# A change to a kernel

A Trainium2 kernel in Tile for eight cores. Each change is traced through the code before it is run; then its result is given, and at the end why.

## The inputs

From the reference program:

~~~python
kernel_name = 'mk_flamingo_gated_d1_seqx_r4_3d3011'
~~~

The reference program's inputs, by name, type and shape, before any split over the cores:

~~~text
x: bfloat16 [4, 512, 512]
ctx_1024: bfloat16 [4, 512, 256]
g_xattn: bfloat16 [1]
g_ffn: bfloat16 [1]
L0_xattn_in_proj_w: bfloat16 [512, 256]
L0_xattn_conv_w: bfloat16 [512, 4]
L0_xattn_conv_b: bfloat16 [512]
L0_xattn_x_proj_w: bfloat16 [48, 512]
L0_xattn_dt_proj_w: bfloat16 [512, 16]
L0_xattn_dt_proj_b: bfloat16 [512]
L0_xattn_A_log: bfloat16 [512, 16]
L0_xattn_D: bfloat16 [512]
L0_ffn_Wr: bfloat16 [32, 512]
L0_ffn_U: bfloat16 [32, 512, 16]
L0_ffn_V: bfloat16 [32, 16, 512]
L0_ffn_attr: bfloat16 [32, 32]
L0_ffn_Wa: bfloat16 [1, 32]
~~~

## The kernel

This version passes the check below.

~~~python
import functools
from types import SimpleNamespace
from concourse import bass, mybir
from concourse.libnrt import (
    TRN2_NUM_CORES_PER_NODE,
    PhysicalAddress,
    get_dma_mask_from_physical,
    logical_to_physical_core_id,
)
from concourse.masks import make_identity
from concourse.kernels.custom_comms.operand import DstId, remote_transfer
F32 = mybir.dt.float32
BF = mybir.dt.bfloat16
ALU = mybir.AluOpType
AF = mybir.ActivationFunctionType
NODE = TRN2_NUM_CORES_PER_NODE
L = 512
NCH = 3
OFF = (0, 256, 384)
WID = (256, 128, 128)
TBS = (128, 64, 64)
N = 16
NH = 4
def input_shard_spec():
    b = ("core_a", "core_b")
    return {
        "x": (b, None, None),
        "ctx_1024": (b, None, None),
        "L0_xattn_dt_proj_w": ("hbm", None),
        "L0_xattn_dt_proj_b": ("hbm",),
        "L0_xattn_A_log": ("hbm", None),
        "L0_xattn_D": ("hbm",),
    }
def _engines(mask, k):
    out, m = 0, 0
    for e in range(16):
        if mask >> e & 1 and m < k:
            out |= 1 << e
            m += 1
    assert m == k, (mask, k)
    return out
@functools.cache
def _plan(node_id_4):
    phys_of = [logical_to_physical_core_id(lg, node_id_4, trn_type="TRN2") for lg in range(NODE)]
    progs = {}
    for lg, ps in enumerate(phys_of):
        base = lg - lg % 8
        rank = lg % 8
        me, mate, root = ps, phys_of[base + (rank ^ 1)], phys_of[base]
        m_mate = get_dma_mask_from_physical(ps, mate)
        e_mate = _engines(m_mate, 8)
        e_self = _engines(get_dma_mask_from_physical(ps, ps) & ~e_mate, 8)
        e_root = _engines(get_dma_mask_from_physical(ps, root), 8)
        progs[ps] = (rank, (me, e_self), (mate, e_mate), (root, e_root))
    return tuple(progs[ph] for ph in range(NODE))
def kernel(tc, ins, outs):
    engines = {mybir.EngineType.PE, mybir.EngineType.Activation, mybir.EngineType.DVE,
               mybir.EngineType.Pool, mybir.EngineType.SP}
    with (
        tc.sbuf_pool(name="const", bufs=1) as cp,
        tc.sbuf_pool(name="work", bufs=6) as wp,
        tc.sbuf_pool(name="small", bufs=2) as sp,
        tc.psum_pool(name="psA", bufs=2) as psA,
        tc.psum_pool(name="psB", bufs=3) as psB,
        tc.psum_pool(name="psY", bufs=1) as psY,
        tc.manual_schedule(engines=engines),
    ):
        _emit(tc, ins, outs[0], cp, wp, sp, psA, psB, psY)
def _emit(tc, ins, out, cp, wp, sp, psA, psB, psY):
    nc = tc.nc
    V, S, G, T, SY = nc.vector, nc.scalar, nc.gpsimd, nc.tensor, nc.sync
    x, ctx = ins["x"], ins["ctx_1024"]
    P = "L0_xattn_"
    n_arms = NODE if _plan(0) == _plan(1) else 4 * NODE
    U32 = mybir.dt.uint32
    def cst(shape, dt, name):
        return cp.tile(shape, dt, name=name)
    def pa(shape, dt=F32):
        return psA.tile(shape, dt, name="pa")
    def pbt(shape, dt=F32):
        return psB.tile(shape, dt, name="pb")
    ctx_s = cst([128, 4, 256], BF, "ctx_s")
    w_s = cst([128, 4, 256], BF, "w_s")
    xp_s = cst([48, 512], BF, "xp_s")
    cw_s = cst([128, 4, 4], BF, "cw_s")
    cb_s = cst([128, 4], BF, "cb_s")
    dtw_s = cst([128, 2, 16], BF, "dtw_s")
    dtb_s = cst([128, 2], BF, "dtb_s")
    al_s = cst([128, 2, 16], BF, "al_s")
    D_s = cst([128, 2], BF, "D_s")
    gx_s = cst([128, 2], BF, "gx_s")
    xz_s = cst([128, 2, 512], BF, "xz_s")
    xr_s = cst([128, NCH, 512], BF, "xr_s")
    U_s = cst([128, 4, 512], BF, "U_s")
    Uc = cst([128, 4, 512], BF, "Uc")
    V_s = cst([128, 4, 512], BF, "V_s")
    wr_s = cst([32, 512], BF, "wr_s")
    at_s = cst([32, 32], BF, "at_s")
    wa_s = cst([32, 1], BF, "wa_s")
    scr = nc.dram_tensor("c_rows", [N, L], BF)
    scrB = nc.dram_tensor("b_diag", [128, 4 * 64 * N], BF)
    S.dma_start(out=w_s[:], in_=ins[P + "in_proj_w"][:, :].rearrange("(t p) d -> p t d", p=128))
    SY.dma_start(out=ctx_s[:], in_=ctx[0].rearrange("(t p) d -> p t d", p=128))
    S.dma_start(out=cw_s[:], in_=ins[P + "conv_w"][:, :].rearrange("(t p) k -> p t k", p=128))
    SY.dma_start(out=xp_s[:], in_=ins[P + "x_proj_w"][:, :])
    SY.dma_start(out=dtw_s[:], in_=ins[P + "dt_proj_w"][:, :].rearrange("(t p) k -> p t k", p=128))
    SY.dma_start(out=cb_s[:], in_=ins[P + "conv_b"][:].rearrange("(t p) -> p t", p=128))
    SY.dma_start(out=dtb_s[:], in_=ins[P + "dt_proj_b"][:].rearrange("(t p) -> p t", p=128))
    SY.dma_start(out=al_s[:], in_=ins[P + "A_log"][:, :].rearrange("(t p) k -> p t k", p=128))
    SY.dma_start(out=D_s[:], in_=ins[P + "D"][:].rearrange("(t p) -> p t", p=128))
    warm = cst([128, 512], BF, "warm")
    V.memset(warm[:].bitcast(U32), 0)
    hs = SY.partition_id() % 2
    for t in range(2):
        SY.dma_start(out=xz_s[:, t, :], in_=x[0, bass.ds(hs * 256 + t * 128, 128), :])
    scrB_v = scrB[:, :].rearrange("p (a f) -> p a f", a=8)
    SY.dma_start(out=scrB_v[:, 1:4:2], in_=warm[:].unsqueeze(1).broadcast_to([128, 2, 512]))
    SY.dma_start(out=scrB_v[:, 4:8], in_=warm[:].unsqueeze(1).broadcast_to([128, 4, 512]))
    SY.dma_start(out=wr_s[:], in_=ins["L0_ffn_Wr"][:, :])
    SY.dma_start(out=at_s[:], in_=ins["L0_ffn_attr"][:, :])
    SY.dma_start(out=wa_s[:], in_=ins["L0_ffn_Wa"][:, :].rearrange("o a -> a o"))
    for c in range(NCH):
        SY.dma_start(out=xr_s[:TBS[c], c, :], in_=x[0, bass.ds(hs * TBS[c] + OFF[c], TBS[c]), :])
    Uv = ins["L0_ffn_U"][:, :, :].rearrange("s (t p) r -> p t s r", p=128)
    def load_u(t):
        SY.dma_start(out=U_s[:, t, :].rearrange("p (s r) -> p s r", r=16), in_=Uv[:, t])
    for t in range(4):
        load_u(t)
    def perm_u(t):
        G.tensor_copy(Uc[:, t, :].rearrange("p (r s) -> p r s", s=32), U_s[:, t, :].rearrange("p (s r) -> p r s", r=16))
    ident = cst([128, 128], BF, "ident")
    make_identity(nc, ident[:])
    G.dma_start(out=gx_s[:, 0:1], in_=ins["g_xattn"][:].unsqueeze(0).broadcast_to([128, 1]))
    G.dma_start(out=gx_s[:, 1:2], in_=ins["g_ffn"][:].unsqueeze(0).broadcast_to([128, 1]))
    S.preload_act_table_set("silu_and_others")
    pw = pbt([128, 512])
    for i in range(7):
        T.matmul(pw[:], warm[:, 0:128], warm[:], start=True, stop=True)
    idS = cst([128, 64], BF, "idS")
    G.tensor_tensor(idS[:], ident[:, 0:64], ident[:, 64:128], ALU.add)
    idN = cst([128, 64, NH], BF, "idN")
    G.tensor_copy(idN[:], idS[:].unsqueeze(2).broadcast_to([128, 64, NH]))
    mhalf = cst([128, 2], F32, "mhalf")
    V.memset(mhalf[:], -0.5)
    mone = cst([128, 1], F32, "mone")
    V.memset(mone[:], -1.0)
    eps = cst([128, 1], F32, "eps")
    V.memset(eps[:], 1e-5)
    ncmean = cst([128, 128], BF, "ncmean")
    V.memset(ncmean[:], -1.0 / 512)
    xin = cst([128, 4, 3 + L], BF, "xin")
    V.memset(xin[:, :, 0:3], 0.0)
    Wrc = cst([128, 4, 33], BF, "Wrc")
    V.memset(Wrc[:, :, 32:33], -1.0 / 512)
    big = cst([128, 2], F32, "big")
    V.memset(big[:], 1.0e30)
    hv = V.partition_id() % 2
    hg = G.partition_id() % 2
    Gt0 = cst([128, 8, 512], BF, "Gt0")
    Gt1 = cst([128, 4, 512], BF, "Gt1")
    Gt2 = cst([128, 4, 512], BF, "Gt2")
    Gt = [Gt0[:], Gt1[:], Gt2[:]]
    ctxT = cst([128, 2, 512], BF, "ctxT")
    wT = cst([128, 2, 512], BF, "wT")
    xpT = cst([128, 4, 48], BF, "xpT")
    dtT = cst([16, 2, 128], BF, "dtT")
    W2T = cst([128, 4, 256], BF, "W2T")
    cwf = cst([128, 4, 4], F32, "cwf")
    cbf = cst([128, 4], F32, "cbf")
    cdg = cst([128, 4, 4, 128], BF, "cdg")
    dtbf = cst([128, 2], F32, "dtbf")
    Df = cst([128, 2], F32, "Df")
    tg = cst([128, 2], F32, "tg")
    u = cst([128, 4, L], BF, "u")
    uo = cst([128, 2, L], BF, "uo")
    sz = cst([128, 2, L], BF, "sz")
    xd = cst([N, L], BF, "xd")
    BT = cst([128, 4, N], BF, "BT")
    dgB = cst([128, 4, 2, 64, 8], BF, "dgB")
    dgH = cst([128, 4, 64, NH], BF, "dgH")
    dgG = cst([128, 2, 64, NH], BF, "dgG")
    nA = cst([128, 2, N], F32, "nA")
    delta = cst([128, 2, L], F32, "delta")
    duP = cst([128, 2, 4, 256], BF, "duP")
    G.memset(duP[:].rearrange("p a b c -> p (a b c)").bitcast(U32), 0)
    duT = cst([128, 2, 2, 4, 128], BF, "duT")
    Cb = cst([128, N, L], BF, "Cb")
    mn = cst([128, 2, L], F32, "mn")
    Ddg = cst([128, 2, 128], BF, "Ddg")
    def tr_w(eh):
        q = pa([128, 2, 256], BF)
        for t in range(2):
            for d in range(2):
                T.transpose(q[:, d, t * 128:(t + 1) * 128], w_s[:, 2 * eh + t, d * 128:(d + 1) * 128], ident[:])
        V.tensor_copy(wT[:, :, eh * 256:(eh + 1) * 256], q[:])
    for d in range(2):
        q = pbt([128, 512], BF)
        for t in range(4):
            T.transpose(q[:, t * 128:(t + 1) * 128], ctx_s[:, t, d * 128:(d + 1) * 128], ident[:])
        S.copy(ctxT[:, d, :], q[:])
    tr_w(0)
    G.tensor_copy(cwf[:, 1:4], cw_s[:, 1:4])
    V.tensor_copy(cwf[:, 0:1], cw_s[:, 0:1])
    def mk_cdg(e):
        eng = V if e < 1 else G
        for k in range(4):
            eng.tensor_scalar(cdg[:, e, k, :], ident[:], cwf[:, e, k:k + 1], 1.0, ALU.mult, ALU.mult)
    def in_proj(e):
        q = pbt([128, 512])
        for d in range(2):
            T.matmul(q[:], wT[:, d, e * 128:(e + 1) * 128], ctxT[:, d, :], start=d == 0, stop=d == 1)
        if e == 0:
            S.copy(xin[:, e, 3:], q[:])
        else:
            V.tensor_copy(xin[:, e, 3:], q[:])
    def conv(e):
        q = pbt([128, 512])
        for k in range(4):
            T.matmul(q[:], cdg[:, e, k, :], xin[:, e, k:k + L], start=k == 0, stop=k == 3)
        S.activation(u[:, e, :], q[:], AF.Silu, bias=cbf[:, e:e + 1])
    mk_cdg(0)
    in_proj(0)
    tr_w(1)
    G.tensor_copy(cbf[:], cb_s[:])
    in_proj(1)
    mk_cdg(1)
    mk_cdg(2)
    mk_cdg(3)
    G.tensor_copy(dtbf[:], dtb_s[:])
    G.tensor_copy(Df[:], D_s[:])
    q = pa([128, 4, 48], BF)
    for e in range(4):
        T.transpose(q[:, e, :], xp_s[:, e * 128:(e + 1) * 128], ident[0:48, 0:48])
    S.copy(xpT[:], q[:])
    q = pa([16, 2, 128], BF)
    for e in range(2):
        T.transpose(q[:, e, :], dtw_s[:, e, :], ident[:])
    S.copy(dtT[:], q[:])
    st6 = cst([128, 2, 6], F32, "st6")
    mvz = cst([128, 2, 2], F32, "mvz")
    rz = cst([128, 2], F32, "rz")
    nmz = cst([128, 2], F32, "nmz")
    mrz = cst([128, 2], F32, "mrz")
    sg = cst([128, 2, L], BF, "sg")
    def z_stats(t):
        V.bn_stats(st6[:, t, :], xz_s[:, t, :])
        V.bn_aggr(mvz[:, t, :], st6[:, t, :])
    def z_rstd():
        V.tensor_scalar(rz[:], mvz[:, :, 1], 1e-5, None, ALU.add)
        G.tensor_tensor(rz[:], rz[:], mhalf[:], ALU.pow)
        G.tensor_tensor(mrz[:], mvz[:, :, 0], rz[:], ALU.mult)
        G.tensor_scalar(nmz[:], mrz[:], -1.0, 1.0, ALU.mult, ALU.mult)
    def z_silu(t):
        S.activation(sg[:, t, :], xz_s[:, t, :], AF.Silu, scale=rz[:, t:t + 1], bias=nmz[:, t:t + 1])
    def z_scale(t):
        G.tensor_scalar(sz[:, t, :], sg[:, t, :], tg[:, 0:1], 1.0, ALU.mult, ALU.mult)
    z_stats(0)
    z_stats(1)
    z_rstd()
    in_proj(2)
    conv(0)
    in_proj(3)
    for k in range(2):
        q = pa([128, 2, 256])
        for j in range(2):
            T.matmul(q[:, j, :], xp_s[0:16, (2 * k + j) * 128:(2 * k + j + 1) * 128],
                     dtT[:].rearrange("p a b -> p (a b)"), start=True, stop=True)
        V.tensor_copy(W2T[:, 2 * k:2 * k + 2], q[:])
    S.activation(tg[:], gx_s[:], AF.Tanh)
    z_silu(0)
    conv(1)
    for e in range(2):
        G.tensor_scalar(Ddg[:, e, :], ident[:], Df[:, e:e + 1], 1.0, ALU.mult, ALU.mult)
    conv(2)
    z_silu(1)
    conv(3)
    S.preload_act_table_set("natural_log_exp_and_others")
    pd = {}
    H = [slice(0, 256), slice(256, 512)]
    def dt_mm(e):
        pd[e] = pa([128, L])
        for k in range(3):
            T.matmul(pd[e][:], W2T[:, k, e * 128:(e + 1) * 128], u[:, k, :], start=k == 0, stop=False, skip_group_check=True)
    def dt_mm_last(e):
        for c in range(2):
            T.matmul(pd[e][:, H[c]], W2T[:, 3, e * 128:(e + 1) * 128], u[:, 3, H[c]], start=False, stop=True, skip_group_check=True)
    def sp_min(e, sl, eng=V):
        eng.tensor_scalar(mn[:, e, sl], pd[e][:, sl], dtbf[:, e:e + 1], 60.0, ALU.add, ALU.min)
    def sp_act(e, sl):
        S.activation(mn[:, e, sl], mn[:, e, sl], AF.Exp)
        S.activation(mn[:, e, sl], mn[:, e, sl], AF.Ln, bias=1.0)
    sixty = cst([128, 1], F32, "sixty")
    G.memset(sixty[:], 60.0)
    s_b = cst([128, 2], F32, "s_b")
    G.tensor_scalar(s_b[:], dtbf[:], -1.0, 60.0, ALU.mult, ALU.add)
    perm_u(0)
    def sp_relu(e, sl):
        S.activation(mn[:, e, sl], pd[e][:, sl], AF.Relu, scale=-1.0, bias=s_b[:, e:e + 1])
    def sp_act2(e, sl):
        S.activation(mn[:, e, sl], mn[:, e, sl], AF.Exp, scale=-1.0, bias=sixty[:])
        S.activation(mn[:, e, sl], mn[:, e, sl], AF.Ln, bias=1.0)
    def sp_max(e, sl):
        V.scalar_tensor_tensor(delta[:, e, sl], pd[e][:, sl], dtbf[:, e:e + 1], mn[:, e, sl], ALU.add, ALU.max)
    def mk_du(e, c, eng, hr):
        blk = slice(0, 4) if c is None else slice(2 * c, 2 * c + 2)
        sl = slice(0, L) if c is None else H[c]
        eng.tensor_tensor(
            duP[:, e, blk].rearrange("p i (q k) -> p i q k", k=64)[:, :, 0:4:3, :],
            delta[:, e, sl].rearrange("p (i h k) -> p i h k", h=2, k=64),
            u[:, bass.ds(hr * 2 + e, 1), sl].rearrange("p o (i h k) -> p (o i) h k", h=2, k=64), ALU.mult)
    qT = {}
    def tr_duT(e, c, al=pbt):
        qT[(e, c)] = q = al([128, 2, 2, 128], BF)
        for i in range(2):
            for h in range(2):
                T.transpose(q[:, h, i, :], duP[:, e, 2 * c + i, h * 128:(h + 1) * 128], ident[:])
    def cp_duT(e, c, eng):
        eng(duT[:, e, :, 2 * c:2 * c + 2], qT.pop((e, c))[:])
    def mk_dgH(c):
        for lb in range(2 * c, 2 * c + 2):
            V.tensor_tensor(dgH[:, lb], idN[:], BT[:, lb, 0:NH].unsqueeze(1).broadcast_to([128, 64, NH]), ALU.mult)
    def mk_dgG():
        for lb in range(2):
            G.tensor_tensor(dgG[:, lb], idN[:], BT[:, lb, NH:2 * NH].unsqueeze(1).broadcast_to([128, 64, NH]), ALU.mult)
    def diag(lb, n0, n1):
        if n1 <= NH:
            return dgH[:, lb, :, n0:n1]
        if n1 <= 2 * NH and lb < 2:
            return dgG[:, lb, :, n0 - NH:n1 - NH]
        return dgB[:, lb, n0 // 8, :, n0 % 8:n0 % 8 + n1 - n0]
    dt_mm(0)
    dt_mm_last(0)
    q = pbt([128, 4, N])
    for lb in range(4):
        for e in range(4):
            T.matmul(q[:, lb, :], u[:, e, lb * 128:(lb + 1) * 128], xpT[:, e, 16:32], start=e == 0, stop=e == 3)
    px16 = pbt([N, L])
    for e in range(4):
        T.matmul(px16[:], xpT[:, e, 32:48], u[:, e, :], start=e == 0, stop=e == 3)
    dt_mm(1)
    dt_mm_last(1)
    sp_min(0, H[0])
    sp_act(0, H[0])
    sp_min(0, H[1])
    V.tensor_copy(BT[:], q[:])
    for hf in range(2):
        SY.dma_start(
            out=bass.AP(tensor=scrB, offset=hf * 64 * 4 * 64 * N, ap=[[4 * 64 * N + 8, 64], [512, 8], [1, 8]]),
            in_=BT[hf * 64:(hf + 1) * 64].rearrange("p b (h n) -> p (b h) n", h=2))
    mk_dgH(0)
    S.activation(nA[:], al_s[:], AF.Exp)
    G.tensor_scalar(nA[:], nA[:], -1.0, 1.0, ALU.mult, ALU.mult)
    S.copy(xd[:], px16[:])
    sp_act(0, H[1])
    SY.dma_start(out=scr[:, :], in_=xd[:])
    def ld_diag(lb0, lb1, h):
        SY.dma_start(
            out=dgB[:, lb0:lb1, h].rearrange("p b l n -> p b (l n)"),
            in_=scrB[:, :].rearrange("p (b h f) -> p b h f", b=4, h=2)[:, lb0:lb1, h])
    def ld_c(n0, n1, sl):
        SY.dma_start(out=Cb[:, n0:n1, sl], in_=scr[n0:n1, sl].unsqueeze(0).broadcast_to([128, n1 - n0, sl.stop - sl.start]))
    ld_diag(0, 2, 1)
    ld_c(0, 4, H[0])
    ld_diag(2, 3, 1)
    ld_c(4, 8, H[0])
    ld_c(8, 12, slice(0, 384))
    ld_c(12, N, slice(0, 384))
    ld_diag(3, 4, 1)
    ld_diag(2, 4, 0)
    ld_c(0, 8, H[1])
    ld_c(8, N, slice(384, L))
    sp_max(0, H[0])
    mk_du(0, 0, V, hv)
    mk_dgH(1)
    G.tensor_copy(uo[:], u[:, bass.ds(hg * 2, 2), :])
    mk_dgG()
    for t in range(2):
        z_scale(t)
    for t in range(1, 4):
        perm_u(t)
    for j in range(4):
        SY.dma_start(out=V_s[j * 32:(j + 1) * 32], in_=ins["L0_ffn_V"][:, j::4, :])
    units = [(0, n, 2, 0, 256) for n in range(0, 8, 2)]
    units += [(0, n, 1, 0, 384) for n in range(8, N)]
    units += [(1, n, 2, 0, 256) for n in range(0, N, 2)]
    units += [(0, n, 4, 256, 384) for n in range(0, 8, 4)]
    units += [(1, n, 4, 256, 384) for n in range(0, N, 4)]
    units += [(e, n, 4, 384, 512) for e in range(2) for n in range(0, N, 4)]
    NU = len(units)
    pbs, dAs, hcs = {}, {}, {}
    a0 = cst([128, 2, 2, N], F32, "a0")
    a0h = cst([128, 2, 2, N], BF, "a0h")
    hA = [cst([128, 8 + 8 * e, 256], BF, f"hA{e}") for e in range(2)]
    hD = cst([128, 8, 384], BF, "hD")
    dC = cst([128, 8, 128], F32, "dC")
    fresh = set()
    hC = [[cdg[:].rearrange("p a b c -> p (a b) c"), xin[:].rearrange("p a b -> p (a b)")[:, 0:N * 128].rearrange("p (a b) -> p a b", a=N)],
          [cst([128, N, 128], BF, f"hC1{k}")[:] for k in range(2)]]
    dH = [cst([128, 2, 8, 128], F32, "dH0"), cst([128, 2, N, 128], F32, "dH1")]
    def hid(e, n0, n1, lo):
        if lo > 256 or (lo and (e or n0 < 8)):
            return hC[e][OFF.index(lo) - 1][:, n0:n1, :]
        if e == 0 and n0 >= 8:
            return hD[:, n0 - 8:n1 - 8, :]
        return hA[e][:, n0:n1, :]
    dn = cst([128, 2, 2, N], F32, "dn")
    def carry_dn(e):
        V.tensor_tensor(dn[:, e], nA[:, e, :].unsqueeze(1).broadcast_to([128, 2, N]),
                        delta[:, e, OFF[1]:L:128].unsqueeze(2).broadcast_to([128, 2, N]), ALU.mult)
    def carry_a(e):
        S.activation(a0[:, e], dn[:, e], AF.Exp)
    def carry(e, k, n0, n1):
        lo = 0 if k == 0 or (e == 0 and n0 >= 8) else OFF[1]
        V.tensor_tensor(a0h[:, e, k, n0:n1], a0[:, e, k, n0:n1], hid(e, n0, n1, lo)[:, :, OFF[k + 1] - 1 - lo], ALU.mult)
    def cut_at(e, *cols):
        st = cols[1] - cols[0] if len(cols) > 1 else 1
        S.copy(delta[:, e, cols[0]:cols[-1] + 1:st], big[:, 0:len(cols)])
        fresh.update((e, col) for col in cols)
    def b_mm(i):
        e, n, cnt, lo, hi = units[i]
        w = hi - lo
        pbs[i] = q = pbt([128, 512])
        qv = q[:, 0:cnt * w].rearrange("p (j l) -> p j l", j=cnt)
        if 10 <= i < NU - 4:
            T.matmul(q[:], ident[:], warm[:], start=True, stop=True, skip_group_check=True)
        for lb in range(lo // 128, hi // 128):
            for h in range(2):
                o = lb * 128 - lo + h * 64
                if cnt == 1:
                    T.matmul(q[:, o:o + 64], duT[:, e, h, lb, :], diag(lb, n, n + 1).rearrange("p l n -> p (l n)"), start=True, stop=True)
                else:
                    T.matmul(qv[:, :, o:o + 64], duT[:, e, h, lb, :], diag(lb, n, n + cnt).rearrange("p l n -> p n l"),
                             start=not lo or o == 0, stop=lo == 0, skip_group_check=True)
        if lo:
            T.matmul(qv[:, :, 0], ident[:], a0h[:, e, OFF.index(lo) - 1, n:n + cnt], start=False, stop=True, skip_group_check=True)
    def exps(i):
        e, n, cnt, lo, hi = units[i]
        if lo:
            return
        if cnt == 1:
            dAs[i] = d = wp.tile([128, 512], F32, name="dA", bufs=5)
            S.activation(d[:, 0:hi], delta[:, e, 0:hi], AF.Exp, scale=nA[:, e, n:n + 1])
        else:
            dAs[i] = d = wp.tile([128, 512], F32, name="dA", bufs=5)
            assert e == 0 or (1, 0) in fresh
            for j in range(2):
                S.activation(d[:, H[j]], delta[:, e, H[0]], AF.Exp, scale=nA[:, e, n + j:n + j + 1])
    def exps_hi(e, n):
        assert (e, 384) in fresh and (e == 0 or (e, 256) in fresh)
        S.activation(dH[e][:, :, n, :], delta[:, e, H[1]].rearrange("p (c l) -> p c l", c=2), AF.Exp, scale=nA[:, e, n:n + 1])
    def exps_c2(n):
        assert (0, 384) in fresh
        S.activation(dC[:, n - 8, :], delta[:, 0, OFF[2]:L], AF.Exp, scale=nA[:, 0, n:n + 1])
    def zero0(n):
        V.memset(dH[0][:, 0, n:n + 4, 0], 0.0)
        if n:
            fresh.add((0, 256))
    def scan(i):
        e, n, cnt, lo, hi = units[i]
        q = pbs.pop(i)
        w = hi - lo
        h = hid(e, n, n + cnt, lo).rearrange("p j l -> p (j l)")
        if lo == 0:
            d = dAs.pop(i)[:, 0:cnt * w]
        elif e == 0 and n >= 8:
            d = dC[:, n - 8:n - 4, :].rearrange("p j l -> p (j l)")
        else:
            assert (e, lo) in fresh or i == 20
            d = dH[e][:, OFF.index(lo) - 1, n:n + 4, :].rearrange("p j l -> p (j l)")
        for sl in H if (e == 0 and cnt == 2) or i == NU - 1 else [slice(0, cnt * w)]:
            V.tensor_tensor_scan(h[:, sl], d[:, sl], q[:, sl], 0.0, ALU.mult, ALU.add)
    def hcm(i):
        e, n, cnt, lo, hi = units[i]
        w = hi - lo
        hcs[i] = t = wp.tile([128, 512], BF, name="hc", bufs=6)
        t = t[:, 0:cnt * w].rearrange("p (j l) -> p j l", j=cnt)
        if i == NU - 1:
            for E, j in ((nc.gpsimd, 0), (nc.vector, 2)):
                E.tensor_tensor(t[:, j:j + 2], hid(e, n + j, n + j + 2, lo), Cb[:, n + j:n + j + 2, lo:hi], ALU.mult)
            return
        E = nc.vector if i in (19, 25, NU - 2) else nc.gpsimd
        E.tensor_tensor(t, hid(e, n, n + cnt, lo), Cb[:, n:n + cnt, lo:hi], ALU.mult)
    pys = {}
    left = {}
    def parts(i):
        e, n, cnt, lo, hi = units[i]
        return [(e, k) for k in range(NCH) if lo <= OFF[k] < hi]
    for i in range(NU):
        for ek in parts(i):
            left[ek] = left.get(ek, 0) + units[i][2]
    done_py = []
    def y_begin(e, c):
        if e == 0:
            t = psY.tile([128, L], F32, name="py0")
            T.matmul(t[:], Ddg[:, e, :], uo[:, e, :], start=True, stop=False, skip_group_check=True)
            for k in range(NCH):
                pys[(0, k)] = t[:, OFF[k]:OFF[k] + WID[k]]
            pys["all"] = t
        else:
            w = WID[c]
            t = psY.tile([128, w], F32, name="py1")
            T.matmul(t[:], Ddg[:, e, :], uo[:, e, OFF[c]:OFF[c] + w], start=True, stop=False, skip_group_check=True)
            pys[(e, c)] = t[:]
    def y_mm(i):
        e, n, cnt, lo, hi = units[i]
        w = hi - lo
        t = hcs.pop(i)
        ek = parts(i)
        for k in ek:
            if k not in pys:
                y_begin(*k)
            left[k] -= cnt
            if left[k] == 0:
                done_py.append(k)
        dst = pys["all"][:, lo:hi] if len(ek) > 1 else pys[ek[0]]
        for j in range(cnt):
            T.matmul(dst, ident[:], t[:, j * w:(j + 1) * w], start=False, stop=left[ek[0]] == 0 and j == cnt - 1, skip_group_check=True)
    y2 = [cst([128, 2, 2, TBS[c]], BF, f"y2_{c}") for c in range(NCH)]
    yr = [cst([128, 4, TBS[c]], BF, f"yr_{c}") for c in range(NCH)]
    yc = mn[:, 0, :]
    def y_cp(c):
        assert left[(0, c)] == 0
        S.copy(yc[:, OFF[c]:OFF[c] + WID[c]], pys[(0, c)])
    def y_end0(c):
        sl = slice(OFF[c], OFF[c] + WID[c])
        G.tensor_tensor(
            y2[c][:, :, 0, :], yc[:, sl].rearrange("p (b l) -> p b l", b=2),
            sz[:, 0, sl].rearrange("p (b l) -> p b l", b=2), ALU.mult)
    def y_end(e, c):
        assert left[(e, c)] == 0
        sl = slice(OFF[c], OFF[c] + WID[c])
        V.tensor_tensor(
            y2[c][:, :, e, :], pys[(e, c)].rearrange("p (b l) -> p b l", b=2),
            sz[:, e, sl].rearrange("p (b l) -> p b l", b=2), ALU.mult)
    WrT = cst([128, 4, 32], BF, "WrT")
    UM = cst([128, 512], BF, "UM")
    awb = cst([128, 32], F32, "awb")
    xrT = cst([128, NCH, 4, 128], BF, "xrT")
    def set_wr():
        q = pa([128, 4, 32], BF)
        for t in range(4):
            T.transpose(q[:, t, :], wr_s[:, t * 128:(t + 1) * 128], ident[0:32, 0:32])
        S.copy(WrT[:], q[:])
    def set_wrc():
        q = pa([128, 4, 32])
        for t in range(4):
            T.matmul(q[:, t, :], ident[:], WrT[:, t, :], start=True, stop=False)
            for k in range(4):
                T.matmul(q[:, t, :], ncmean[:], WrT[:, k, :], start=False, stop=k == 3)
        S.copy(Wrc[:, :, 0:32], q[:])
    um = {}
    def set_um(k):
        if k == 0:
            um["q"] = pa([128, 512])
        for t in range(2 * k, 2 * k + 2):
            T.matmul(um["q"][:], ncmean[:], Uc[:, t, :], start=t == 0, stop=t == 3)
        if k:
            S.copy(UM[:], um["q"][:])
    def set_uc(t):
        V.tensor_tensor(Uc[:, t, :], Uc[:, t, :], UM[:], ALU.add)
    atT = cst([32, 32], BF, "atT")
    def set_at():
        q = pa([32, 32], BF)
        T.transpose(q[:], at_s[:], ident[0:32, 0:32])
        S.copy(atT[:], q[:])
    def set_aw():
        q = pa([128, 32])
        T.matmul(q[:], wa_s[:].broadcast_to([32, 128]), atT[:], start=True, stop=True)
        S.activation(awb[:], q[:], AF.Exp, scale=-1.0)
        S.activation(awb[:], awb[:], AF.Ln, bias=1.0)
        S.activation(awb[:], awb[:], AF.Exp, scale=-1.0)
        G.tensor_scalar(awb[:], awb[:], 0.2, 1.0, ALU.mult, ALU.mult)
    def set_xrT(c):
        tp = TBS[c]
        q = pa([128, 4, 128], BF)
        for t in range(4):
            T.transpose(q[:, t, 0:tp], xr_s[:tp, c, t * 128:(t + 1) * 128], ident[:tp, :tp])
        S.copy(xrT[:, c, :, 0:tp], q[:, :, 0:tp])
    def own(c, sl):
        return Gt[c][:, 0, sl] if TBS[c] == 128 else Gt[c][0:64, 0, sl]
    def ffn(c):
        st = {}
        last = c == NCH - 1
        E = V if c else G
        al = pbt if last else pa
        tp = TBS[c]
        def s0a():
            st["ps"] = ps = al([128, 33])[:tp]
            for t in range(4):
                T.matmul(ps, xrT[:, c, t, 0:tp], Wrc[:, t, :], start=t == 0, stop=False, skip_group_check=True)
        def s0b():
            st["px"] = px = psY.tile([128, 512], F32, name="py0" if last else "px")[:tp]
            T.matmul(px, ident[:tp, :tp], xr_s[:tp, c, :], start=True, stop=False, skip_group_check=True)
        def s0c():
            if c:
                st["ph"] = al([128, 4, TBS[1]])
                hid_mm(xrT[:, c, :, 0:tp], True)
                return
            st["ph"] = pa([128, 512])
            for t in range(4):
                T.matmul(st["ph"], xrT[:, c, t, 0:tp], Uc[:, t, :], start=t == 0, stop=False, skip_group_check=True)
        def hid_mm(x, first):
            for m in range(4):
                for t in range(4):
                    T.matmul(st["ph"][:, m, :], Uc[:, t, m * 128:(m + 1) * 128], x[:, t, :],
                             start=first and m == t == 0, stop=not first and t == 3, skip_group_check=True)
        def s1():
            ps, ph = st["ps"], st["ph"]
            for t in range(4):
                T.matmul(ps, yr[c][:, t, :], Wrc[:, t, :], start=False, stop=t == 3, skip_group_check=True)
            if c == 1:
                s0b()
            px = st["px"]
            for t in range(4):
                T.matmul(px[:, t * 128:(t + 1) * 128], yr[c][:, t, :], ident[:], start=False, stop=t == 3, skip_group_check=True)
        def s1h():
            if c:
                hid_mm(yr[c], False)
                return
            for t in range(4):
                T.matmul(st["ph"], yr[c][:, t, :], Uc[:, t, :], start=False, stop=t == 3, skip_group_check=True)
        def tile(shape, dt, name, **kw):
            return sp.tile([128] + shape, dt, name=name, **kw)[:tp]
        def s2():
            nm = tile([1], F32, "nm")
            S.copy(nm, st["ps"][:, 32:33])
            if c != 1:
                s2d()
            sq = tile([512], BF, "sq", bufs=1)
            ssq = tile([1], F32, "ssq")
            S.activation(sq, st["px"], AF.Square, bias=nm, accum_out=ssq)
            st["r"] = r = tile([1], F32, "r")
            lv = tile([1], F32, "lv")
            S.activation(lv, ssq, AF.Ln, scale=1.0 / 512, bias=eps[:tp])
            S.activation(r, lv, AF.Exp, scale=-0.5)
            if c != 1:
                s2e()
        def s2d():
            st["m8"] = m8 = tile([8], F32, "m8")
            st["sd"] = sd = tile([32], F32, "sd")
            V.max(m8, st["ps"][:, 0:32])
            V.tensor_scalar(sd, st["ps"][:, 0:32], m8[:, 0:1], None, ALU.subtract)
        def s2e():
            sd, r = st["sd"], st["r"]
            st["ex"] = ex = tile([32], F32, "ex")
            st["Z"] = Z = tile([1], F32, "Z")
            S.activation(ex, sd, AF.Exp, scale=r, accum_out=Z)
            if c:
                s2b()
            st["rt"] = rt = tile([1], F32, "rt")
            S.activation(rt, r, AF.Copy, scale=tg[:tp, 1:2])
            if c:
                st["x1"] = x1 = tile([512], F32, "x1")
                S.copy(x1, st["px"])
        def s2b():
            if c:
                st["phs"] = phs = sp.tile([128, 4, TBS[1]], F32, name="phs1")
                S.copy(phs[:], st["ph"][:])
                return
            st["phs"] = phs = tile([512], BF, "phs", bufs=1)
            S.copy(phs, st["ph"])
        def s3():
            em = tile([32], BF if c else F32, "em")
            sm = tile([1], F32, "sm")
            V.scalar_tensor_tensor(em, st["ps"][:, 0:32], st["m8"][:, 1:2], st["ex"], ALU.is_ge, ALU.mult, accum_out=sm)
            st["sm"], st["em"] = sm, em
            if c:
                st["eT"] = q = pbt([128, TBS[1]])
                for m in range(4):
                    T.matmul(q[m * 32:(m + 1) * 32, :], em, ident[:tp, :tp], start=True, stop=True, skip_group_check=True, tile_position=(0, m * 32))
                s3b()
            else:
                k1()
                s3b()
                k2()
                k4()
                k5()
                emk = tile([32], F32, "emk")
                G.tensor_scalar(emk, em, st["num"], st["rr"], ALU.mult, ALU.mult)
                mk_w(emk)
        def s3b():
            jk = tile([32], F32, "jk")
            st["ga"] = ga = tile([1], F32, "ga")
            V.scalar_tensor_tensor(jk, st["em"], 1.0, awb[:tp], ALU.mult, ALU.mult, accum_out=ga)
        def mk_w(em):
            st["w"] = w = tile([512], BF, "w", bufs=1)
            G.tensor_tensor(
                w.rearrange("p (r s) -> p r s", s=32), st["phs"].rearrange("p (r s) -> p r s", s=32),
                em.unsqueeze(1).broadcast_to([tp, 16, 32]), ALU.mult)
        def s4a():
            if c:
                st["p1"] = q = pa([128, 512])[:tp]
                for t in range(4):
                    T.matmul(q[:, 0:256], yr[0][:, t, 0:tp], U_s[:, t, 0:256], start=True, stop=True)
            else:
                st["p1"] = q = pa([128, 4, 128], BF)
                for t in range(12):
                    T.transpose(q[:, t % 4, :], U_s[:, t % 4, 0:128], ident[:])
        def s4():
            if c:
                st["wv"] = wv = sp.tile([128, 4, TBS[1]], BF, name="wv1")
                for k in range(2):
                    V.tensor_tensor(wv[:, 2 * k:2 * k + 2, :], st["phs"][:, 2 * k:2 * k + 2, :],
                                    st["eT"].unsqueeze(1).broadcast_to([128, 2, TBS[1]]), ALU.mult)
                return
            q = st["p1"]
            for m in range(4):
                T.transpose(q[:, m, :], st["w"][:, m * 128:(m + 1) * 128], ident[:tp, :tp])
            st["wv"] = wv = sp.tile([128, 4, 128], BF, name="wv", bufs=1)[:, :, 0:tp]
            S.copy(wv, q)
        def k1():
            st["den"] = den = tile([1], F32, "den")
            V.tensor_scalar(den, st["Z"], 1e-8, st["sm"], ALU.mult, ALU.add)
        def k2():
            st["rd"] = rd = tile([1], F32, "rd")
            V.reciprocal(rd, st["den"])
        def k4():
            st["num"] = num = tile([1], F32, "num")
            E.tensor_scalar(num, st["den"], 0.9, st["ga"], ALU.mult, ALU.add)
        def k5():
            st["rr"] = rr = tile([1], F32, "rr")
            V.tensor_scalar(rr, st["rd"], st["rd"], st["rt"], ALU.mult, ALU.mult)
        def k6():
            st["k"] = k = tile([1], F32, "k")
            V.tensor_tensor(k, st["num"], st["rr"], ALU.mult)
        def s4b():
            wv = st["wv"]
            if last:
                st["pv"] = [(pbt([128, 256])[:tp], H[j]) for j in range(2)]
                for pv, sl in st["pv"]:
                    for m in range(4):
                        T.matmul(pv, wv[:, m, :], V_s[:, m, sl], start=m == 0, stop=m == 3)
            elif c:
                pv = st["p1"]
                for m in range(4):
                    T.matmul(pv, wv[:, m, :], V_s[:, m, :], start=m == 0, stop=m == 3)
                st["pv"] = [(pv, slice(0, 512))]
            else:
                for m in range(4):
                    T.matmul(st["px"], wv[:, m, :], V_s[:, m, :], start=False, stop=m == 3, skip_group_check=True)
        def s5():
            if c == 0:
                S.copy(own(c, slice(0, 512)), st["px"])
                return
            for pv, sl in st["pv"]:
                V.scalar_tensor_tensor(own(c, sl), pv, st["k"], st["x1"][:, sl], ALU.mult, ALU.add)
        return SimpleNamespace(**{f.__name__: f for f in (s0a, s0b, s0c, s1, s1h, s2, s2d, s2e, s2b, s3, s4a, s4, k1, k2, k4, k5, k6, s4b, s5)})
    with tc.collective(replica_groups=[list(range(8))], shared_outs=[t[:] for t in yr + [Gt0, Gt1, Gt2]], sems=2 * NCH + 1) as cc:
        def send(c):
            for arm in tc.SwitchCoreId([mybir.EngineType.Pool], n=n_arms):
                rank, me, mate, root = _plan(arm.node_id_4 & 1)[arm.pa.phys]
                h = rank % 2
                ts = []
                for (dst, eng), blk in ((me, h), (mate, 1 - h)):
                    pad = PhysicalAddress.from_phys(dst)
                    ts.append(remote_transfer(
                        dst_ids=[DstId(rid=pad.rid, pnc=pad.pnc)], dma_engine_mask=eng,
                        remote_sem=cc.sems[c].sem,
                        src=y2[c][:, blk, :, :], dst=yr[c][:, 2 * h:2 * h + 2, :]))
                cc.remote_dma_fused(ts)
        def recv(c):
            cc.wait_inc(cc.sems[c], 16, acquire=[yr[c][:]])
        def gather(c, parts):
            tp = TBS[c]
            for arm in tc.SwitchCoreId([mybir.EngineType.Pool, mybir.EngineType.SP], n=n_arms):
                rank, me, mate, root = _plan(arm.node_id_4 & 1)[arm.pa.phys]
                pad = PhysicalAddress.from_phys(root[0])
                if rank:
                    for sl, sem in parts:
                        cc.remote_dma_fused([remote_transfer(
                            dst_ids=[DstId(rid=pad.rid, pnc=pad.pnc)], dma_engine_mask=root[1],
                            remote_sem=cc.sems[sem].sem,
                            src=own(c, sl), dst=Gt[c][:, rank, sl] if tp == 128 else Gt[c][(rank % 2) * 64:(rank % 2) * 64 + 64, rank // 2, sl])])
                else:
                    for sl, sem in parts:
                        cc.wait_inc(cc.sems[sem], 56, acquire=[Gt[c][:, :, sl]])
                        if tp == 128:
                            for j in range(8):
                                SY.dma_start(out=out[j // 2, OFF[c] + j % 2 * 128:OFF[c] + j % 2 * 128 + 128, :], in_=Gt[c][:, j, :])
                        else:
                            SY.dma_start(out=out[:, OFF[c]:OFF[c] + 128, sl].rearrange("b p f -> p b f"), in_=Gt[c][:, :, sl])
        f0, f1, f2 = ffn(0), ffn(1), ffn(2)
        side = {}
        def at(i, fn, *a):
            side.setdefault(i, []).append((fn, a))
        FL = slice(0, 512)
        at(1, sp_relu, 1, FL)
        at(1, sp_act2, 1, FL)
        at(5, sp_max, 1, FL)
        at(5, carry_dn, 1)
        at(3, carry_a, 0)
        at(3, cut_at, 0, 384)
        at(6, mk_du, 1, None, V, hv)
        at(7, tr_duT, 1, 0, pa)
        at(8, cp_duT, 1, 0, S.copy)
        at(8, carry_a, 1)
        at(8, cut_at, 1, 0)
        at(8, cut_at, 1, 256, 384)
        at(9, tr_duT, 1, 1, pa)
        at(10, cp_duT, 1, 1, S.copy)
        for n in range(8):
            at((5, 6, 7, 8, 14, 15, 16, 17)[n], exps_hi, 0, n)
            at(25 + n // 2, exps_c2, 8 + n)
        for n in range(N):
            at((18, 19, 19, 20, 20, 20, 21, 21, 21, 22, 22, 22, 23, 23, 23, 23)[n], exps_hi, 1, n)
        at(5, set_wr)
        at(5, set_at)
        at(8, set_wrc)
        at(8, set_aw)
        for c in range(NCH):
            at((12, 26, 15)[c], set_xrT, c)
        at(12, set_um, 0)
        at(12, set_um, 1)
        for t in range(4):
            at(16 + t // 2, set_uc, t)
        at(20, zero0, 0)
        at(21, zero0, 4)
        at(14, carry, 0, 0, 0, 8)
        at(20, carry, 1, 0, 0, 16)
        at(23, carry, 0, 1, 0, 8)
        at(23, carry, 0, 1, 8, 16)
        at(26, carry, 1, 1, 0, 16)
        at(17, f0.s0a)
        at(17, f0.s0b)
        at(18, f0.s0c)
        at(21, y_end, 1, 0)
        at(21, send, 0)
        at(23, recv, 0)
        at(23, f0.s1)
        at(23, f0.s1h)
        at(24, f0.s2)
        at(24, f0.s2b)
        at(26, f0.s3)
        at(27, f0.s4a)
        at(28, f0.s4)
        at(28, f1.s0c)
        at(29, f0.s4b)
        at(29, f0.s5)
        at(28, y_end, 1, 1)
        at(28, send, 1)
        at(30, gather, 0, [(FL, 3)])
        at(29, f1.s0a)
        at(30, recv, 1)
        at(30, f1.s1)
        at(31, f1.s1h)
        at(32, f1.s2)
        pw = psY.tile([128, L], F32, name="px")
        def keep_warm(n):
            for _ in range(n):
                T.matmul(pw[:], ident[:], warm[:], start=True, stop=True)
        tr_duT(0, 0)
        cp_duT(0, 0, V.tensor_copy)
        sp_max(0, H[1])
        b_mm(0)
        exps(0)
        carry_dn(0)
        scan(0)
        hcm(0)
        mk_du(0, 1, V, hv)
        b_mm(1)
        keep_warm(5)
        exps(1)
        exps(2)
        exps(3)
        tr_duT(0, 1)
        cp_duT(0, 1, S.copy)
        b_mm(2)
        keep_warm(2)
        early = (carry, carry_a, zero0, cut_at, cp_duT, exps_hi, exps_c2)
        done = 0
        for i in range(1, NU):
            for k in done_py:
                if k == (0, 1):
                    at(i + 1, y_cp, 1)
                    at(i + 2, y_end0, 1)
                elif k[0] == 0:
                    y_cp(k[1])
                    at(min(i + 1, NU - 1), y_end0, k[1])
            done_py.clear()
            if i + 3 < NU:
                exps(i + 3)
            for fn, a in side.get(i, ()):
                if fn in early:
                    fn(*a)
            if i + 2 < NU:
                b_mm(i + 2)
            if i < 9:
                keep_warm(2 if i == 1 else 1)
            for fn, a in side.get(i, ()):
                if fn not in early:
                    fn(*a)
            scan(i)
            hcm(i)
            lag = 4 if i < 12 else 3 if i < 18 else 1 if i in (20, 26) else 2
            while done <= i - lag:
                y_mm(done)
                done += 1
        f1.s2d()
        f1.s2e()
        f2.s0a()
        f2.s0b()
        while done < NU:
            y_mm(done)
            done += 1
        y_end(1, 2)
        send(2)
        f2.s0c()
        f1.s3()
        f1.s4a()
        f1.k1()
        f1.k2()
        f1.s4()
        f1.k4()
        f1.k5()
        f1.k6()
        recv(2)
        f2.s1()
        f1.s4b()
        f2.s1h()
        f2.s2()
        f1.s5()
        gather(1, [(slice(0, 512), 4)])
        f2.s3()
        f2.k1()
        f2.k2()
        f2.s4()
        f2.k4()
        f2.k5()
        f2.k6()
        f2.s4b()
        f2.s5()
        gather(2, [(H[0], 5), (H[1], 6)])
~~~

## The check

Each version is built for the chip and then run in the instruction-level simulator with its race detector on. The run must end, and the outputs must be finite and agree with the reference within bounds. A version can fail by a data race, a semaphore race, a deadlock, NaN or inf, wrong values, a read of memory that it has not written, or a refusal by the build. The simulator fills memory that was never written with NaN and refuses most reads of bytes that still belong to an earlier tile. Tile gives a tile its slot at its first write; tiles of one tag take their slots in the order in which the code first writes them, while other ready work may be reordered; a deadlock over slots is found when the kernel is built.

## Change 1, to the kernel above

~~~diff
--- before.py
+++ after.py
@@ -501,7 +501,7 @@
             t = psY.tile([128, w], F32, name="py1")
             T.matmul(t[:], Ddg[:, e, :], uo[:, e, OFF[c]:OFF[c] + w], start=True, stop=False, skip_group_check=True)
             pys[(e, c)] = t[:]
-    def y_mm(i):
+    def y_mm(i, order=None):
         e, n, cnt, lo, hi = units[i]
         w = hi - lo
         t = hcs.pop(i)
@@ -513,8 +513,9 @@
             if left[k] == 0:
                 done_py.append(k)
         dst = pys["all"][:, lo:hi] if len(ek) > 1 else pys[ek[0]]
-        for j in range(cnt):
-            T.matmul(dst, ident[:], t[:, j * w:(j + 1) * w], start=False, stop=left[ek[0]] == 0 and j == cnt - 1, skip_group_check=True)
+        order = order or range(cnt)
+        for j in order:
+            T.matmul(dst, ident[:], t[:, j * w:(j + 1) * w], start=False, stop=left[ek[0]] == 0 and j == order[-1], skip_group_check=True)
     y2 = [cst([128, 2, 2, TBS[c]], BF, f"y2_{c}") for c in range(NCH)]
     yr = [cst([128, 4, TBS[c]], BF, f"yr_{c}") for c in range(NCH)]
     yc = mn[:, 0, :]
@@ -875,7 +876,8 @@
                     at(i + 2, y_end0, 1)
                 elif k[0] == 0:
                     y_cp(k[1])
-                    at(min(i + 1, NU - 1), y_end0, k[1])
+                    if k[1] == 1:
+                        at(i + 1, y_end0, k[1])
             done_py.clear()
             if i + 3 < NU:
                 exps(i + 3)
@@ -897,11 +899,13 @@
                 done += 1
         f1.s2d()
         f1.s2e()
+        y_end0(2)
+        while done < NU - 1:
+            y_mm(done)
+            done += 1
         f2.s0a()
         f2.s0b()
-        while done < NU:
-            y_mm(done)
-            done += 1
+        y_mm(NU - 1, (2, 3, 0, 1))
         y_end(1, 2)
         send(2)
         f2.s0c()
~~~

### Trace

1. The hunks in order.
   - `y_mm(i, order=None)`: a new parameter, no buffer touched yet.
   - The inner loop of `y_mm` runs over `order`, and `stop` compares with `order[-1]`. It touches the PSUM tiles `py0`/`py1` and the `hc` slots.
   - In the main loop, `at(min(i + 1, NU - 1), y_end0, k[1])` becomes `if k[1] == 1: at(i + 1, y_end0, k[1])`. It touches `y2_c`, `yc` (a view of `mn`) and `sz`.
   - After the loop, `y_end0(2)` is issued. The drain now stops before `NU - 1`, `f2.s0a()` and `f2.s0b()` follow, and then `y_mm(NU - 1, (2, 3, 0, 1))`. Tags: `pb`, `py0`, `py1`, `hc`.

2. Unit numbers. Units 0–3 are (e 0, n 0..6, cnt 2, 0–256). Units 4–11 are (e 0, n 8..15, cnt 1, 0–384). Units 12–19 are (e 1, cnt 2, 0–256). Units 20–21 are e 0 and 22–25 are e 1 over 256–384. Units 26–29 are e 0 and 30–33 are e 1 over 384–512. So NU = 34. The `left` counts are (0,0): 4·2 + 8·1 = 16; (0,1): 8·1 + 2·4 = 16; (0,2): 4·4 = 16; (1,2): 16.

3. `y_mm` without `order`. `order = order or range(cnt)` gives `range(1)`, `range(2)` or `range(4)`, all truthy because cnt is at least 1. `order[-1]` is `cnt - 1`, as before, so the flags of units 0–32 are unchanged.

4. `y_mm(33, (2, 3, 0, 1))`. Does a reordered group lose its start? The start for (1,2) is the `Ddg` matmul in `y_begin`, which runs when `y_mm(30)` first meets (1,2). With lag 2, `y_mm(30)` is issued at i = 32 and `y_mm(31)` at i = 33; the drain issues 32 and then the new call issues 33. All four matmuls of unit 33 have `start=False` over the same 128 columns, so their sum only changes its addition order. `stop` is set at j = 1, the last one; the Trainium skill's PSUM page says that the last flag has no observable effect. `hcm(33)` writes j 0–1 on the Pool engine and j 2–3 on the Vector engine, and both are issued at i = 33, before any of these reads. This place closes.

5. Moving `f2.s0a()` and `f2.s0b()` relative to the drain. `s0a` opens a `pb` tile; `b_mm(33)` was the last earlier `pb` user, issued at i = 31, and its scan is issued at i = 33. `s0b` for the last chunk opens `py0` with one slot. The earlier `py0` tile is read by `y_cp(2)`: `y_mm(29)` is issued at i = 31, which appends (0,2), and at i = 32 the branch `elif k[0] == 0` calls `y_cp(2)`. That read is issued before `s0b`, and nothing later reads the old `py0`. `y_mm(32)` and `y_mm(33)` write `py1`, another tile and so another bank. `y_mm(33)` waits on no work of `s0a` or `s0b` but PE order, and those wait on nothing that comes after `y_mm(33)`. No cycle of slots arises here.

6. The third hunk: which chunk still gets its `y_end0`? The printed test is:
   `if k == (0, 1): at(i + 1, y_cp, 1); at(i + 2, y_end0, 1)`
   `elif k[0] == 0: y_cp(k[1]); if k[1] == 1: at(i + 1, y_end0, k[1])`.
   The `elif` is reached only when k is not (0,1). With k[0] = 0 the remaining values of k[1] are 0 and 2, so `k[1] == 1` is never true inside it and the scheduling line is dead.

7. Chunk 2. At i = 32, `y_cp(2)` writes `yc[:, 384:512]`. The added `y_end0(2)` after the loop reads it and writes `y2_2[:, :, 0, :]`. `y_end(1, 2)` writes `[:, :, 1, :]`, and `send(2)` follows both. Chunk 2 is complete.

8. Chunk 1. `y_mm(21)`: at i = 22 the lag is 2, so done reaches unit 20; at i = 23 unit 21 is issued and `left[(0,1)]` falls to 0. At i = 24 the first branch schedules `y_cp(1)` at 25 and `y_end0(1)` at 26. `send(1)` is at 28. Chunk 1 is complete.

9. Chunk 0. The lag is 3 for i from 12 to 17, so `y_mm(11)` is issued at i = 14 and appends (0,0). At i = 15 the loop enters the `elif`, calls `y_cp(0)`, and the test `0 == 1` fails. Is `y_end0(0)` called elsewhere? The `side` entries before the loop name `y_end, 1, 0` at 21 and no `y_end0`; after the loop only `y_end0(2)` is printed. So `y_end0(0)` is never issued, and in the version before the change it was placed at i = 16.

10. Who then writes `y2_0[:, :, 0, :]`? The writers of `y2[c]` are `y_end0` (index 0 of the third axis) and `y_end(e, c)`, which is called for e = 1 only. `y2_0` is a `const` tile of its own name, shape [128, 2, 2, 128] in bf16. After i = 21 only `[:, :, 1, :]` holds data: of each partition's 512 elements, 256 have no writer under that name.

11. The reader. `at(21, y_end, 1, 0)` is followed by `at(21, send, 0)`. Each transfer has `src=y2[c][:, blk, :, :]`, both values of the e axis, so half of every block sent was never written. This holds on every core and for both destinations. The bytes land in `yr_0[:, 2h, :]`, which `f0.s1` feeds to the PE through `Wrc`. The half written by `y_end(1, 0)` gives the tile a slot, so the build has no plain reason to object that the tile is empty.

12. Form of the failure. The unwritten bytes hold the simulator's NaN fill, and the first access that meets them is the send of chunk 0. Any NaN in the hidden products comes after that read, from the same bytes.

13. Forecast. Steps 3 to 5 show no fault in the reordered tail. Step 9 shows the call for chunk 0 removed on every schedule, and steps 10 and 11 put its reader at `send(0)`. The first thing met should be a read of never-written SBUF in `y2_0`; NaN further on is its consequence.

Verdict before the run: it reads memory that it has not written, or goes out of bounds (chance of passing: 2 in 100).

### Result

The version read memory that it had not written, or went out of bounds.

~~~text
concourse.bass_interp.WorkerFailure: Worker process crashed during simulation: 5 (exit code 1)
Worker 5 raised RuntimeError: Attempt to read data for sbuf tensor y2_0_441 (id: 83) accessed memory that's partially uninitialized
~~~

## Trying a fix

Steps 9 to 11 found it: the partially uninitialized `y2_0_441` (id: 83) that Worker 5 reads is chunk 0's `y2_0`, left without `y_end0(0)`. The test `k[1] == 1` must select 0, so that the call returns to i = 16 while chunk 2 keeps its late call.

~~~diff
--- before.py
+++ after.py
@@ -877,5 +877,5 @@
                 elif k[0] == 0:
                     y_cp(k[1])
-                    if k[1] == 1:
+                    if k[1] == 0:
                         at(i + 1, y_end0, k[1])
             done_py.clear()
~~~

Chunk 0 enters the branch at i = 15, so `y_end0(0)` runs at i = 16, before `send(0)` at i = 21. Chunk 2 fails the test and is multiplied once, after the loop; chunk 1 keeps its own branch. No tile is added. The remaining risk is a fault in the moved tail that the early refusal hid, but its `pb` and `py0` orders are unchanged and `y_cp(2)` precedes `s0b`. Chance of passing: 95 in 100.

The patched version passed the check.

The run confirms that the reordered tail and the late `y_end0(2)` pass together once chunk 0 has its call again; neither of the two was run alone, so neither is proven by itself, and the patched version was not run on a chip. The patch cures the fault: the missing product is written, and no order is added. It gives up no part of the change, and the printed code shows no second place to mend.

## Why change 1 failed

The rule that decides the case is stated in the check: a version fails by a read of memory that it has not written. The message's `partially uninitialized` shows that a tile written in one half does not escape it.

Before the change, `at(min(i + 1, NU - 1), y_end0, k[1])` had no test of its own. It queued the product for whatever chunk the `elif` received, so chunks 0 and 2 were both served.

A chip would compute from unwritten bytes (not run): the e = 0 half of chunk 0 would be whatever bytes SBUF held, sent to the core itself and to its mate and fed to `f0.s1`.

The trace in hindsight. The forecast was right, and by the true cause. Step 6 decided it by showing that the inner test is dead; steps 9 to 11 followed it to chunk 0 and to `send(0)`. Recounted: (0,0) needs 8 + 8 = 16, reached with `y_mm(11)` at i = 14; `y_mm(21)` falls at i = 23. The failing run settles that the build accepts the half-written tile, which step 11 had left as a likelihood. The pass of the patched version agrees with steps 3 to 5 on the reordered tail, which it keeps as the change wrote it.

To carry over. When a condition is added inside an `elif`, list the values that earlier branches leave to it. Then check that each chunk's producer call is still issued before the send that reads its buffer.
